# A change to a kernel

A Trainium2 kernel in Tile for eight cores. Each change is traced through the code before it is run; then its result is given, and at the end why.

## The inputs

From the reference program:

~~~python
kernel_name = 'mk_seq_preln_d1_jaxref_r4_17151c'
_drawn_inputs = setup_float32
def setup_float32(seed: int=0):
    np.random.seed(seed)
    _w = jnp.asarray
    def _L0_attn_setup():
        import jax, jax.numpy as jnp
        import numpy as np
        DIM_MODEL = 512
        DQK = 64
        DV = 64
        NUM_HEADS = 32
        NUM_GROUPS = 8
        H_PER_G = NUM_HEADS // NUM_GROUPS
        ROPE_THETA = 10000.0
        RMS_EPS = 1e-06
        def _rope(x):
            d = x.shape[-1]
            s = x.shape[-2]
            inv_freq = 1.0 / ROPE_THETA ** (jnp.arange(0, d, 2, dtype=jnp.float32) / d)
            ang = jnp.arange(s, dtype=jnp.float32)[:, None] * inv_freq[None, :]
            cos, sin = (jnp.cos(ang), jnp.sin(ang))
            x1, x2 = (x[..., :d // 2], x[..., d // 2:])
            return jnp.concatenate([x1 * cos - x2 * sin, x2 * cos + x1 * sin], axis=-1)
        key = jax.random.key(0)
        k1, k2, k3 = jax.random.split(key, 3)
        b, s = (2, 512)
        concat = NUM_HEADS * DQK + NUM_GROUPS * (DQK + DV)
        x = jax.random.normal(k1, (b, s, DIM_MODEL), dtype=jnp.float32)
        w_in = jax.random.normal(k2, (concat, DIM_MODEL), dtype=jnp.float32) * DIM_MODEL ** (-0.5)
        w_out = jax.random.normal(k3, (DIM_MODEL, NUM_HEADS * DV), dtype=jnp.float32) * (NUM_HEADS * DV) ** (-0.5)
        rms_w = jnp.ones((DIM_MODEL,), dtype=jnp.float32)
        return {'x': x, 'w_in': w_in, 'w_out': w_out, 'rms_w': rms_w}
    _L0_attn_in = _L0_attn_setup()
    def _L0_ffn_setup():
        import jax, jax.numpy as jnp
        import numpy as np
        D_MODEL = 512
        D_EXPERT = 2048
        EPS = 1e-08
        def ternary_quant(w):
            scale = jnp.mean(jnp.abs(w)) + EPS
            q = jnp.clip(jnp.round(w / scale), -1.0, 1.0) * scale
            return w + jax.lax.stop_gradient(q - w)
        key = jax.random.key(0)
        k_x, k_up, k_gate, k_down = jax.random.split(key, 4)
        std_in = 1.0 / np.sqrt(D_MODEL)
        std_exp = 1.0 / np.sqrt(D_EXPERT)
        return {'x': jax.random.normal(k_x, (4, 512, D_MODEL), dtype=jnp.float32), 'W_up': jax.random.normal(k_up, (D_EXPERT, D_MODEL), dtype=jnp.float32) * std_in, 'W_gate': jax.random.normal(k_gate, (D_EXPERT, D_MODEL), dtype=jnp.float32) * std_in, 'W_down': jax.random.normal(k_down, (D_MODEL, D_EXPERT), dtype=jnp.float32) * std_exp}
    _L0_ffn_in = _L0_ffn_setup()
    _d = {'L0_attn_x': _L0_attn_in['x'], 'L0_attn_w_in': _L0_attn_in['w_in'], 'L0_attn_w_out': _L0_attn_in['w_out'], 'L0_attn_rms_w': _L0_attn_in['rms_w'], 'L0_ffn_W_up': _L0_ffn_in['W_up'], 'L0_ffn_W_gate': _L0_ffn_in['W_gate'], 'L0_ffn_W_down': _L0_ffn_in['W_down']}
    _x0 = _d['L0_attn_x']
    _d['L0_attn_x'] = jax.random.normal(jax.random.fold_in(jax.random.key(0), 1), (1, 2048, 512), dtype=_x0.dtype)
    del _x0
    return _d
def setup_float32(seed=0):
    import zlib
    import numpy as np
    out = dict(_drawn_inputs(seed))
    spreads = {'L0_attn_rms_w': (1.0, 0.6)}
    factors = {}
    for name, (base, spread) in spreads.items():
        noise = np.random.default_rng([zlib.crc32(name.encode()), seed]).standard_normal(out[name].shape)
        drawn = base * np.exp(spread * noise) if base else spread * noise
        out[name] = jnp.asarray(drawn.astype(out[name].dtype))
    for name, factor in factors.items():
        out[name] = (out[name] * factor).astype(out[name].dtype)
    return out
def setup_inputs():
    return {k: jnp.asarray(v).astype(jnp.bfloat16) for k, v in setup_float32(0).items()}
~~~

## The kernel

This version passes the check below.

~~~python
import numpy as np
from concourse import mybir
import concourse.bass as bass
from concourse.kernels.custom_comms.mesh import tile_mesh_allgather_device, tile_mesh_alltoall_device
F = mybir.ActivationFunctionType
A = mybir.AluOpType
BF = mybir.dt.bfloat16
F32 = mybir.dt.float32
I32 = mybir.dt.int32
X = mybir.AxisListType.X
G = [list(range(8))]
CORES = ("core_a", "core_b", "hbm")
def input_shard_spec():
    return {
        "L0_attn_w_out": (None, CORES),
        "L0_ffn_W_up": (CORES, None),
        "L0_ffn_W_gate": (CORES, None),
        "L0_ffn_W_down": (None, CORES),
    }
def _tables():
    p = np.arange(128) % 64
    b0, b1, i = p // 32, (p // 16) % 2, p % 16
    f = b0 * 16 + i
    inv = 1.0 / 10000.0 ** (2.0 * f / 64.0)
    ang = np.arange(2048, dtype=np.float64)[None, :] * inv[:, None]
    cos = np.cos(ang)
    sin = np.sin(ang) * np.where(b1 == 0, -1.0, 1.0)[:, None]
    rope = np.stack([cos, sin], axis=1).astype(np.float32)
    d = b1 * 32 + b0 * 16 + i
    perm = np.zeros((64, 64), np.float32)
    perm[d[:64], p[:64]] = 1.0
    eye = np.eye(128, dtype=np.float32)
    pq = np.zeros((128, 128), np.float32)
    pq[:64, :64] = perm
    pq[64:, 64:] = perm
    pk = np.eye(128, dtype=np.float32)
    pk[:64, :64] = perm
    k = np.arange(128)[:, None]
    q = np.arange(128)[None, :]
    tri = (q >= k).astype(np.float32)
    misc = np.concatenate([eye, pq, pk, tri], axis=1)
    return rope, misc
def kernel(tc, ins, outs):
    nc = tc.nc
    x = ins["L0_attn_x"][0]
    w_in, w_out, rms = ins["L0_attn_w_in"], ins["L0_attn_w_out"], ins["L0_attn_rms_w"]
    W_up, W_gate, W_down = ins["L0_ffn_W_up"], ins["L0_ffn_W_gate"], ins["L0_ffn_W_down"]
    out = outs[0][0]
    rope_np, misc_np = _tables()
    import ml_dtypes
    rope_d = nc.inline_tensor(rope_np.astype(ml_dtypes.bfloat16), name="rope_tab")
    misc_d = nc.inline_tensor(misc_np.astype(ml_dtypes.bfloat16), name="misc_tab")
    sb = tc.sbuf_pool(name="sb", bufs=1)
    wk = tc.sbuf_pool(name="wk", bufs=2)
    with sb as sb, wk as wk, tc.psum_pool(name="pS", bufs=2) as pS, tc.psum_pool(
        name="pO", bufs=2
    ) as pO, tc.psum_pool(name="pM", bufs=2) as pM:
        woT = sb.tile([128, 8, 2, 512], BF, name="woT")
        x0, y0 = woT[:, 0:4, 0, :], woT[:, 0:4, 1, :]
        ones = sb.tile([128, 128], F32, name="ones")
        nc.vector.memset(ones[:], 1.0)
        warm = sb.tile([128, 1], F32, name="warm")
        nc.scalar.activation(warm[:], ones[:, 0:1], F.Exp)
        for h in range(2):
            eng = nc.scalar if h else nc.sync
            eng.dma_start(
                out=x0[:, 2 * h : 2 * h + 2, :],
                in_=x[256 * h : 256 * h + 256, :].rearrange("(a p) d -> p a d", p=128),
            )
        misc = sb.tile([128, 4, 128], BF, name="misc")
        nc.scalar.dma_start(out=misc[:], in_=misc_d[:, :].rearrange("p (a b) -> p a b", a=4))
        ident, permq, permk, tri = (misc[:, i, :] for i in range(4))
        pid = nc.sync.partition_id()
        xt = sb.tile([128, 2, 512], BF, name="xt")
        wi = sb.tile([128, 3, 512], BF, name="wi")
        rw = sb.tile([128, 4], BF, name="rw")
        nc.sync.dma_start(out=wi[0:64, 2, :], in_=w_in[bass.ds(pid * 64 + 2048, 64), :])
        nc.sync.dma_start(out=wi[64:128, 2, :], in_=w_in[bass.ds(pid * 64 + 2560, 64), :])
        with nc.allow_non_contiguous_dma(reason="512 values"):
            nc.scalar.dma_start(out=rw[:], in_=rms[:].rearrange("(k p) -> p k", p=128))
        nc.sync.dma_start(
            out=wi[:, 0:2, :],
            in_=w_in[bass.ds(pid * 256, 256), :].rearrange("(a p) d -> p a d", p=128),
        )
        for h in range(2):
            nc.sync.dma_start(
                out=xt[64 * h : 64 * h + 64, :, :],
                in_=x.rearrange("(i q) d -> q i d", i=2)[bass.ds(pid * 64 + 512 * h, 64), :, :],
            )
        rope = sb.tile([128, 4, 2, 512], BF, name="rope")
        wu = sb.tile([128, 2, 512], BF, name="wu")
        wg = sb.tile([128, 2, 512], BF, name="wg")
        wd = sb.tile([128, 4, 256], BF, name="wd")
        wo = sb.tile([128, 4, 256], BF, name="wo")
        k2 = sb.tile([128, 8, 128], BF, name="k2")
        vaug = sb.tile([128, 16, 65], BF, name="vaug")
        nc.gpsimd.memset(vaug[:], 1.0)
        st = sb.tile([128, 6, 6], F32, name="st")
        mv = sb.tile([128, 6, 2], F32, name="mv")
        vv = sb.tile([128, 8], F32, name="vv")
        rs = sb.tile([128, 8], F32, name="rs")
        nb = sb.tile([128, 2], F32, name="nb")
        rwf = sb.tile([128, 4], F32, name="rwf")
        xres = sb.tile([128, 2, 512], F32, name="xres")
        x3res = sb.tile([64, 512], F32, name="x3res")
        yTo = sb.tile([128, 4, 64, 4], BF, name="yTo")
        yTs = [sb.tile([128, 2, 512, 4], BF, name=f"yT{i}") for i in range(2)]
        def yT(c):
            return yTs[c // 2][:, c % 2, :, :]
        def rsqrt(dst, v, n, p=128, eng=nc.vector):
            h = wk.tile([p, n], I32, tag="rq_h")
            nc.vector.tensor_scalar(h[:], v.bitcast(I32), 1, None, A.arith_shift_right)
            g = wk.tile([p, n], I32, tag="rq_g")
            eng.tensor_scalar(g[:], h[:], -1.0, 1597463007.0, A.mult, A.add)
            cur = g[:].bitcast(F32)
            for it in range(2):
                t = wk.tile([p, n], F32, tag="rq_t")
                eng.tensor_tensor(t[:], cur, cur, op=A.mult)
                if eng is nc.vector:
                    eng.scalar_tensor_tensor(t[:], t[:], -0.5, v, A.mult, A.mult)
                else:
                    eng.tensor_tensor(t[:], t[:], v, op=A.mult)
                    eng.tensor_scalar(t[:], t[:], -0.5, 1.5, A.mult, A.add)
                nt = wk.tile([p, n], F32, tag="rq_n")
                o = dst if it == 1 else nt[:]
                if eng is nc.vector:
                    eng.scalar_tensor_tensor(o, t[:], 1.5, cur, A.add, A.mult)
                else:
                    eng.tensor_tensor(o, t[:], cur, op=A.mult)
                cur = o
        def ln_factors(a, b, v, eng):
            for i in range(a, b):
                nc.vector.bn_aggr(mv[:, i, :], st[:, i, :])
            eng.tensor_scalar(vv[:, a:b], mv[:, a:b, 1], 1.0 + 1e-6, 1e-11, A.mult, A.add)
            if v > b:
                eng.tensor_scalar(vv[:, b:v], mv[:, a:b, 1], 1e-5, None, A.add)
            rsqrt(rs[:, a:v], vv[:, a:v], v - a, eng=eng)
        def ln_first():
            for i in range(4):
                nc.vector.bn_stats(st[:, i, :], x0[:, i, :])
            ln_factors(0, 4, 4, nc.vector)
            for i in range(4):
                nc.vector.tensor_scalar(
                    y0[:, i, :], x0[:, i, :], mv[:, i, 0:1], rs[:, i : i + 1], A.subtract, A.mult
                )
            for j in range(2):
                nc.vector.bn_stats(st[:, 4 + j, :], xt[:, j, :])
            ln_factors(4, 6, 8, nc.gpsimd)
            nc.gpsimd.tensor_tensor(nb[:], mv[:, 4:6, 0], rs[:, 4:6], op=A.mult)
            nc.gpsimd.tensor_scalar(nb[:], nb[:], -1.0, None, A.mult)
            for i in range(4):
                pool, tag = (pM, "mm") if i < 2 else (pO, "O")
                pt = pool.tile([128, 4, 128], BF, tag=tag)
                for k in range(4):
                    nc.tensor.transpose(pt[:, k, :], y0[:, i, 128 * k : 128 * k + 128], ident)
                dst = yT(0)[:, 128 * i : 128 * i + 128, :].rearrange("p t k -> p k t")
                nc.scalar.activation(dst, pt[:], F.Copy)
        def warm_up(n, pool=pO, tag="O"):
            junk = pool.tile([128, 512], F32, tag=tag)
            for i in range(n):
                nc.tensor.matmul(
                    junk[:], lhsT=ident, rhs=misc[:].rearrange("p a b -> p (a b)"), start=True, stop=True
                )
        gathered = []
        def ln_own(i):
            y = wk.tile([128, 512], BF, tag="y2")
            nc.scalar.activation(
                y[:], xt[:, i, :], F.Identity, bias=nb[:, i : i + 1], scale=rs[:, 4 + i : 5 + i]
            )
            pt = pM.tile([128, 4, 128], BF, tag="mm")
            for k in range(4):
                nc.tensor.transpose(pt[:, k, :], y[:, 128 * k : 128 * k + 128], ident)
            for c in ((1,) if i == 0 else (2, 3)):
                h = 64 * (c % 2)
                gathered.append(
                    nc.scalar.activation(yTo[:, c, :, :].rearrange("p t k -> p k t"), pt[:, :, h : h + 64], F.Copy)
                )
                tile_mesh_allgather_device(
                    tc,
                    yT(c).rearrange("p (r t) k -> p r t k", r=8),
                    yTo[:, c, :, :],
                    "R p t k -> S p R t k",
                    replica_groups=G,
                    stream="y",
                )
        wqT = sb.tile([128, 4, 256], BF, name="wqT")
        wkvT = sb.tile([128, 4, 3, 64], BF, name="wkvT")
        wvT = wkvT[:, :, 2, :]
        def prep_in():
            nc.scalar.activation(rwf[:], rw[:], F.Copy)
            pk = pS.tile([128, 4, 128], BF, tag="S")
            for k in range(4):
                nc.tensor.transpose(pk[:, k, :], wi[:, 2, 128 * k : 128 * k + 128], permk)
            pq = pS.tile([128, 4, 256], BF, tag="S")
            for k in range(4):
                for a in range(2):
                    nc.tensor.transpose(
                        pq[:, k, 128 * a : 128 * a + 128], wi[:, a, 128 * k : 128 * k + 128], permq
                    )
            for k in range(4):
                nc.scalar.activation(
                    wkvT[:, k, 0:3:2, :],
                    pk[:, k, :].rearrange("p (a b) -> p a b", a=2),
                    F.Copy,
                    scale=rwf[:, k : k + 1],
                )
            nc.scalar.activation(wkvT[:, :, 1, :], wkvT[:, :, 0, :], F.Copy)
            for k in range(4):
                nc.scalar.activation(wqT[:, k, :], pq[:, k, :], F.Copy, scale=rwf[:, k : k + 1])
        def load(t, w):
            nc.sync.dma_start(out=t[:], in_=w[:, :].rearrange("(a p) d -> p a d", p=128))
        nc.sync.dma_start(out=rope[:, 0, :, :], in_=rope_d[:, :, 0:512])
        load(wu, W_up)
        load(wg, W_gate)
        load(wd, W_down)
        for c in range(1, 4):
            nc.sync.dma_start(out=rope[:, c, :, :], in_=rope_d[:, :, 512 * c : 512 * c + 512])
        load(wo, w_out)
        pend = []
        def flush():
            for e in list(pend):
                e.pop(0)()
                if not e:
                    pend.remove(e)
        def drain():
            while pend:
                flush()
        qT = sb.tile([128, 2, 2048], BF, name="qT")
        qS = sb.tile([128, 2, 2048], BF, name="qS")
        swap = [i ^ 16 for i in range(32)]
        def proj(c, m):
            cs = slice(512 * c, 512 * c + 512)
            ps = pM.tile([128, 512], F32, tag="mm")
            for k in range(4):
                w = wkvT[:, k, 0:2, :].rearrange("p a b -> p (a b)") if m == 2 else wqT[:, k, 128 * m : 128 * m + 128]
                nc.tensor.matmul(ps[:], lhsT=w, rhs=yT(c)[:, :, k], start=(k == 0), stop=(k == 3))
            def post():
                raw = wk.tile([128, 512], BF, tag="raw")
                nc.scalar.activation(raw[:], ps[:], F.Copy)
                t1 = wk.tile([128, 512], BF, tag="t1")
                t2 = wk.tile([128, 512], BF, tag="t2")
                on_dve = c == 0 and m == 0
                if not on_dve:
                    nc.gpsimd.tensor_tensor(t1[:], raw[:], rope[:, c, 0, :], op=A.mult)
                def rot():
                    sw = wk.tile([128, 512], BF, tag="sw")
                    nc.vector.stream_shuffle(sw[:].bitcast(F32), raw[:].bitcast(F32), swap)
                    if on_dve:
                        nc.vector.tensor_tensor(t1[:], raw[:], rope[:, c, 0, :], op=A.mult)
                    nc.vector.tensor_tensor(t2[:], sw[:], rope[:, c, 1, :], op=A.mult)
                def join():
                    if m == 2:
                        for par in range(2):
                            r = slice(64 * par, 64 * par + 64)
                            v1 = t1[r, :].rearrange("p (a b n) -> p a b n", a=2, b=2)[:, :, par, :]
                            v2 = t2[r, :].rearrange("p (a b n) -> p a b n", a=2, b=2)[:, :, par, :]
                            nc.vector.tensor_tensor(k2[r, 2 * c : 2 * c + 2, :], v1, v2, op=A.add)
                    else:
                        nc.vector.tensor_tensor(qT[:, m, cs], t1[:], t2[:], op=A.add)
                        eng = nc.vector if on_dve else nc.gpsimd
                        eng.tensor_copy(qS[64:128, m, cs], qT[0:64, m, cs])
                        eng.tensor_copy(qS[0:64, m, cs], qT[64:128, m, cs])
                pend.append([rot, join])
            pend.append([post])
            yield 1.05
        def kv(c):
            yield from proj(c, 2)
            yield from vproj(c)
        def vproj(c):
            pv = pM.tile([128, 4, 64], F32, tag="mm")
            for t in range(4):
                for k in range(4):
                    nc.tensor.matmul(
                        pv[:, t, :],
                        lhsT=yT(c)[:, 128 * t : 128 * t + 128, k],
                        rhs=wvT[:, k, :],
                        start=(t == 0 and k == 0),
                        stop=(k == 3),
                        skip_group_check=True,
                    )
            pend.append([lambda: nc.vector.tensor_copy(vaug[:, 4 * c : 4 * c + 4, 0:64], pv[:])])
            yield 0.55
        den = sb.tile([128, 4, 4, 4], F32, name="den")
        NT = (128, 64, 64)
        oT = [[sb.tile([128, 8, n], BF, name=f"oT{i}{p}") for p in range(2)] for i, n in enumerate(NT)]
        oR = [[sb.tile([128, 8, n], BF, name=f"oR{i}{p}") for p in range(2)] for i, n in enumerate(NT)]
        units, groups = [], []
        for c in range(4):
            for hd in range(4):
                u = dict(c=c, hd=hd)
                gs = [[(4 * c, 0, 0), (4 * c + 1, 1, 0), (4 * c + 3, 3, 384)], [(4 * c + 2, 2, 0)]]
                gs += [[(j, 0, 0), (j + 1, 0, 0)] for j in range(0, 4 * c, 2)]
                for i, g in enumerate(gs):
                    groups.append(dict(u=u, g=g, gi=i, first=i == 0, last=i == len(gs) - 1))
                units.append(u)
        osbs = {}
        def row_max(u, ntri, eyef):
            c, hd = u["c"], u["hd"]
            m, hi = hd // 2, hd % 2
            qq = (qS, qT) if hi else (qT, qS)
            nm = wk.tile([128, 4], F32, tag="nm")
            for i in range(4):
                qb = 4 * c + i
                parts = []
                for par in range(2):
                    r = slice(64 * par, 64 * par + 64)
                    pairs = (qb - par) // 2 + 1
                    parts += [(par, r, a, min(a + 4, pairs)) for a in range(0, pairs, 4)]
                pm = wk.tile([128, 4], F32, tag="pm")
                for s_, (par, r, a, b) in enumerate(parts):
                    ps = pM.tile([128, 4, 128], F32, tag="mm")
                    diag = qb % 2 == par and b == qb // 2 + 1
                    nc.tensor.matmul(
                        ps[:, 0 : b - a, :],
                        lhsT=qq[par][r, m, 128 * qb : 128 * qb + 128],
                        rhs=k2[r, a:b, :],
                        start=True,
                        stop=not diag,
                        skip_group_check=True,
                    )
                    if diag:
                        nc.tensor.matmul(
                            ps[:, b - a - 1, :], lhsT=ntri, rhs=ident, start=False, stop=True, skip_group_check=True
                        )
                    nc.vector.tensor_reduce(
                        pm[:, s_ : s_ + 1], ps[:, 0 : b - a, :].rearrange("p a b -> p (a b)"), axis=X, op=A.max
                    )
                nc.vector.tensor_reduce(nm[:, i : i + 1], pm[:, 0 : len(parts)], axis=X, op=A.max)
            nc.vector.tensor_scalar(nm[:], nm[:], -1.0, None, A.mult)
            pt = pM.tile([4, 128], F32, tag="mm")
            nc.tensor.transpose(pt[:], nm[:], eyef)
            nmT = wk.tile([4, 128], F32, tag="nmT")
            nc.vector.tensor_copy(nmT[:], pt[:])
            return nmT
        def scores(G_, exact=None):
            u, c = G_["u"], G_["u"]["c"]
            m, hi = u["hd"] // 2, u["hd"] % 2
            qq = (qS, qT) if hi else (qT, qS)
            S = pS.tile([128, 2, 512], F32, tag="S")
            for j, q0, col in G_["g"]:
                par = j % 2
                r = slice(64 * par, 64 * par + 64)
                nc.tensor.matmul(
                    S[:, par, col : col + 512 - 128 * q0],
                    lhsT=k2[r, j // 2, :],
                    rhs=qq[par][r, m, 512 * c + 128 * q0 : 512 * c + 512],
                    start=(col == 0),
                    stop=exact is None,
                    skip_group_check=True,
                )
                if exact is None:
                    continue
                nmT, ntri, eyef = exact
                for q_ in range(q0, 4):
                    cc = col + 128 * (q_ - q0)
                    o = S[:, par, cc : cc + 128]
                    if j == 4 * c + q_:
                        nc.tensor.matmul(o, lhsT=ident, rhs=ntri, start=False, stop=False, skip_group_check=True)
                    nc.tensor.matmul(
                        o,
                        lhsT=eyef[0:4, q_ : q_ + 1].to_broadcast([4, 128]),
                        rhs=nmT[:],
                        start=False,
                        stop=True,
                        skip_group_check=True,
                    )
            P = wk.tile([128, 2, 512], BF, tag="P", bufs=5)
            G_["P"] = P
            if G_["gi"] == 1:
                nc.scalar.activation(P[:, 0, 0:256], S[:, 0, 0:256], F.Exp, scale=0.125)
            else:
                nc.scalar.activation(P[:], S[:], F.Exp, scale=0.125)
        def masks(G_):
            P = G_["P"]
            if G_["gi"] == 1:
                nc.vector.tensor_tensor(P[:, 0, 0:128], P[:, 0, 0:128], tri, op=A.mult)
            elif G_["gi"] == 0:
                nc.vector.tensor_tensor(
                    P[:, :, 0:128], P[:, :, 0:128], tri.unsqueeze(1).to_broadcast([128, 2, 128]), op=A.mult
                )
                nc.vector.tensor_tensor(P[:, 1, 384:512], P[:, 1, 384:512], tri, op=A.mult)
        def values(G_):
            u, P = G_["u"], G_["P"]
            c, hd = u["c"], u["hd"]
            if G_["first"]:
                O = pO.tile([128, 4, 65], F32, tag="O")
                u["O"] = O
            O = u["O"]
            for j, q0, col in G_["g"]:
                for q_ in range(q0, 4):
                    cc = col + 128 * (q_ - q0)
                    nc.tensor.matmul(
                        O[:, q_, :],
                        lhsT=P[:, j % 2, cc : cc + 128],
                        rhs=vaug[:, j, :],
                        start=(G_["first"] and j == 4 * c and q_ == 0),
                        stop=(G_["last"] and j == G_["g"][-1][0]),
                        skip_group_check=True,
                    )
            if not G_["last"]:
                return
            if hd == 0:
                osb = wk.tile([128, 4, 256], BF, tag="osb")
                osbs[c] = osb
            osb = osbs[c]
            nc.vector.tensor_copy(den[:, c, hd, :], O[:, :, 64])
            rc = wk.tile([128, 4], F32, tag="rc")
            nc.vector.reciprocal(rc[:], den[:, c, hd, :])
            nc.vector.tensor_tensor(
                osb[:, :, 64 * hd : 64 * hd + 64],
                O[:, :, 0:64],
                rc[:].unsqueeze(2).to_broadcast([128, 4, 64]),
                op=A.mult,
            )
        def pair_out(c, p):
            osb = osbs[c]
            T = max(0, c - 1)
            pt = pM.tile([128, 4, 128], BF, tag="mm")
            for i in range(4):
                nc.tensor.transpose(pt[:, i, :], osb[:, i, 128 * p : 128 * p + 128], ident)
            def post():
                h = 64 if c == 1 else 0
                nc.vector.tensor_copy(
                    oT[T][p][:, :, h : h + 64].rearrange("p (a b) t -> p a b t", b=2),
                    pt[:].rearrange("p a (b t) -> p a b t", b=2),
                )
                if c > 0:
                    tile_mesh_alltoall_device(tc, oR[T][p][:], oT[T][p][:], replica_groups=G, stream="a")
            pend.append([post])
            yield 0.3
        ab = sb.tile([128, 3], F32, name="ab")
        abR = sb.tile([128, 8, 3], F32, name="abR")
        ab1 = sb.tile([128, 3], F32, name="ab1")
        thr = sb.tile([128, 2, 3], F32, name="thr")
        sc = sb.tile([128, 3], F32, name="sc")
        scl = sb.tile([128, 2], F32, name="scl")
        wuT = sb.tile([128, 8, 4, 256], BF, name="wuT")
        wgT = sb.tile([128, 8, 4, 256], BF, name="wgT")
        wdT = sb.tile([128, 8, 2, 512], BF, name="wdT")
        def scales(i):
            w = (wu, wg, wd)[i]
            ja = wk.tile([128, 1024], BF, tag="tg", bufs=1)
            nc.scalar.activation(ja[:], w[:].rearrange("p a b -> p (a b)"), F.Abs, accum_out=ab[:, i : i + 1])
            if i == 2:
                tile_mesh_allgather_device(
                    tc, abR[:], ab[:], "R p k -> S p R k", replica_groups=G, stream="w"
                )
        def scales2():
            nc.vector.tensor_reduce(ab1[:], abR[:].rearrange("p r k -> p k r"), axis=X, op=A.add)
            ps = pM.tile([128, 3], F32, tag="mm")
            nc.tensor.matmul(ps[:], lhsT=ones[:], rhs=ab1[:], start=True, stop=True)
            nc.vector.tensor_scalar(sc[:], ps[:], 1.0 / (2048 * 512), 1e-8, A.mult, A.add)
            nc.vector.tensor_scalar(thr[:, 0, :], sc[:], 0.5, None, A.mult)
            nc.vector.tensor_scalar(thr[:, 1, :], sc[:], -0.5, None, A.mult)
            nc.vector.tensor_scalar(scl[:, 0:1], sc[:, 0:1], -0.5, None, A.mult)
            nc.vector.tensor_tensor(scl[:, 1:2], sc[:, 1:2], sc[:, 2:3], op=A.mult)
            nc.vector.tensor_tensor(scl[:, 1:2], scl[:, 1:2], scl[:, 0:1], op=A.mult)
        def prep_wo():
            woTo = wk.tile([128, 2, 512], BF, tag="wTo")
            for a in range(2):
                pt = pM.tile([128, 4, 128], BF, tag="mm")
                for m in range(4):
                    nc.tensor.transpose(pt[:, m, :], wo[:, m, 128 * a : 128 * a + 128], ident)
                def post(a=a, pt=pt):
                    nc.vector.tensor_copy(woTo[:, a, :], pt[:].rearrange("p a b -> p (a b)"))
                    if a == 1:
                        tile_mesh_allgather_device(
                            tc, woT[:], woTo[:], "R p a m -> S p R a m", replica_groups=G, stream="w"
                        )
                pend.append([post])
                yield 0.3
        tq = []
        def ternary(i):
            w = (wu, wg, wd)[i]
            g = wk.tile([128, 1024], BF, tag="tg", bufs=1)
            wf = w[:].rearrange("p a b -> p (a b)")
            nc.vector.tensor_scalar(g[:], wf, thr[:, 0, i : i + 1], None, A.is_gt)
            nc.vector.scalar_tensor_tensor(wf, wf, thr[:, 1, i : i + 1], g[:], A.is_lt, A.subtract)
            tq.append(wf)
        def prep_ffn():
            for i, allw in enumerate((wuT, wgT, wdT)):
                pend.append([lambda: ternary(i)])
                yield -3
                drain()
                dst = wk.tile([128, 1024], BF, tag="wTo")
                for a in range(2):
                    pt = pM.tile([128, 4, 128], BF, tag="mm")
                    for k in range(4):
                        s_ = 512 * a + 128 * k if i < 2 else 256 * k + 128 * a
                        nc.tensor.transpose(pt[:, k, :], tq[i][:, s_ : s_ + 128], ident)
                    def post(a=a, pt=pt, dst=dst, i=i, allw=allw):
                        if i < 2:
                            d = dst[:].rearrange("p (k e) -> p k e", k=4)
                            nc.vector.tensor_copy(d[:, :, 128 * a : 128 * a + 128], pt[:])
                        else:
                            d = dst[:].rearrange("p (a m) -> p a m", a=2)
                            nc.vector.tensor_copy(d[:, a, :], pt[:].rearrange("p a b -> p (a b)"))
                        if a == 1:
                            pat = "R p k e -> S p R k e"
                            tile_mesh_allgather_device(tc, allw[:], d, pat, replica_groups=G, stream="w")
                    pend.append([post])
                    yield 0.3
        gat = [
            yTs[0][:].rearrange("p a t k -> p (a t k)").rearrange("p (r d) -> p r d", r=8),
            yTs[1][0:64].rearrange("p a t k -> p (a t k)").rearrange("p (r d) -> p r d", r=8),
            yTs[0][0:64].rearrange("p a t k -> p (a t k)").rearrange("p (r d) -> p r d", r=8),
        ]
        x1s = [sb.tile([n, 512], F32, name=f"x1_{i}") for i, n in enumerate(NT)]
        y2Ts = [sb.tile([128, 4, n], BF, name=f"y2T{i}") for i, n in enumerate(NT)]
        xress = [xres[:, 0, :], xres[0:64, 1, :], x3res[:]]
        def residual():
            for i in range(2):
                nc.vector.tensor_scalar(
                    xres[:, i, :], xt[:, i, :], mv[:, 4 + i, 0:1], rs[:, 6 + i : 7 + i], A.subtract, A.mult
                )
                nc.gpsimd.tensor_tensor(xres[:, i, :], xres[:, i, :], xt[:, i, :], op=A.add)
            nc.gpsimd.tensor_copy(x3res[:], xres[64:128, 1, :])
        def outproj(T):
            n = NT[T]
            x1 = x1s[T][:]
            po = pM.tile([n, 512], F32, tag="mm")
            for i in range(16):
                nc.tensor.matmul(
                    po[:],
                    lhsT=oR[T][i // 8][:, i % 8, :],
                    rhs=woT[:, i % 8, i // 8, :],
                    start=(i == 0),
                    stop=(i == 15),
                )
                if i == 3 or i == 7 or i == 11:
                    yield 1.05
            st2 = wk.tile([128, 6], F32, tag="st2")
            mv2 = wk.tile([128, 2], F32, tag="mv2")
            ve = wk.tile([128, 1], F32, tag="ve")
            r2 = wk.tile([128, 1], F32, tag="r2")
            y2 = wk.tile([128, 512], BF, tag="y2")
            def p1():
                nc.vector.tensor_tensor(x1, po[:], xress[T], op=A.add)
            def p2():
                nc.vector.bn_stats(st2[0:n, :], x1)
                nc.vector.bn_aggr(mv2[0:n, :], st2[0:n, :])
                nc.vector.tensor_scalar(ve[0:n, :], mv2[0:n, 1:2], 1e-5, None, A.add)
            def p3():
                rsqrt(r2[0:n, :], ve[0:n, :], 1, n)
            def p4():
                nc.vector.tensor_scalar(y2[0:n, :], x1, mv2[0:n, 0:1], r2[0:n, :], A.subtract, A.mult)
            pend.append([p1, p2, p3, p4])
            yield -6
            drain()
            pt = pM.tile([128, 4, n], BF, tag="mm")
            for k in range(4):
                nc.tensor.transpose(pt[:, k, :], y2[0:n, 128 * k : 128 * k + 128], ident[0:n, 0:n])
            pend.append([lambda: nc.vector.tensor_copy(y2Ts[T][:], pt[:])])
            yield 0.3
        hTs = {}
        def upgate(T, split):
            n = NT[T]
            hT = wk.tile([128, 16, n], BF, tag=f"hT{n}", bufs=1)
            hTs[T] = hT
            drain()
            per = 256 // n
            for g in range(16 // per):
                if split:
                    pair = pS.tile([128, 2, 512], F32, tag="S")
                    pu, pg = pair[:, 0, 0:256], pair[:, 1, 0:256]
                else:
                    bank = pM.tile([128, 2, 256], F32, tag="mm")
                    pu, pg = bank[:, 0, :], bank[:, 1, :]
                for dst, w in ((pu, wuT), (pg, wgT)):
                    for e in range(per):
                        et = per * g + e
                        for k in range(4):
                            nc.tensor.matmul(
                                dst[:, n * e : n * e + n],
                                lhsT=w[:, et // 2, k, 128 * (et % 2) : 128 * (et % 2) + 128],
                                rhs=y2Ts[T][:, k, :],
                                start=(e == 0 and k == 0 and (split or dst is pu)),
                                stop=(k == 3),
                                skip_group_check=True,
                            )
                th = wk.tile([128, 256], F32, tag="th")
                def p1(th=th, pu=pu):
                    nc.scalar.activation(th[:], pu, F.Tanh, scale=scl[:, 0:1])
                def p2(th=th, pu=pu, pg=pg, g=g):
                    uu = wk.tile([128, 256], BF, tag="uu")
                    nc.vector.scalar_tensor_tensor(uu[:], th[:], 1.0, pu, A.add, A.mult)
                    nc.vector.tensor_tensor(
                        hT[:, per * g : per * g + per, :].rearrange("p a b -> p (a b)"), uu[:], pg, op=A.mult
                    )
                pend.append([p1, p2])
                yield 1.05
        def down(T):
            n, hT = NT[T], hTs[T]
            drain()
            pd = pM.tile([n, 512], F32, tag="mm")
            for e in range(16):
                nc.tensor.matmul(
                    pd[:], lhsT=hT[:, e, :], rhs=wdT[:, e // 2, e % 2, :], start=(e == 0), stop=(e == 15)
                )
                if e == 3 or e == 7 or e == 11:
                    yield 1.05
            def post():
                x2 = wk.tile([128, 512], BF, tag="x2")
                nc.vector.scalar_tensor_tensor(x2[0:n, :], pd[:], scl[0:n, 1:2], x1s[T][:], A.mult, A.add)
                tile_mesh_allgather_device(tc, gat[T], x2[0:n, :], "R p d -> S p R d", replica_groups=G, stream="o")
                for h in range(n // 64):
                    c = h if T == 0 else T + 1
                    nc.sync.dma_start(
                        out=out[512 * c : 512 * c + 512, :].rearrange("(r t) d -> t r d", r=8),
                        in_=gat[T][64 * h : 64 * h + 64],
                    )
            pend.append([post])
            yield 1.05
        def q(c):
            yield from proj(c, 0)
            yield from proj(c, 1)
        def run(*gens):
            for g in gens:
                for _ in g:
                    while len(pend) > 1:
                        flush()
        fill = [
            [0, 4, kv(1)],
            [0, 6, q(1)],
            [2, 99, prep_wo()],
            [8, 19, kv(2)],
            [8, 21, q(2)],
            [14, 99, prep_ffn()],
            [24, 43, kv(3)],
            [24, 45, q(3)],
            [30, 99, outproj(0)],
            [36, 99, upgate(0, False)],
            [36, 99, down(0)],
            [54, 99, outproj(1)],
            [56, 99, upgate(1, False)],
            [56, 99, down(1)],
        ]
        n = len(groups)
        def step(i, forced):
            for t in fill:
                if t[0] <= i and (not forced or t[1] <= i):
                    while len(pend) > 1:
                        flush()
                    cost = next(t[2], None)
                    if cost is None:
                        fill.remove(t)
                        return 0.0
                    if cost < 0:
                        for o in fill[fill.index(t) :]:
                            if o is t or o[1] == 99:
                                o[0] = max(o[0], i - cost)
                        return 0.0
                    return cost
            return None
        def rate(i):
            return 0.5 if i < 24 else 0.62
        def fillers(i, credit):
            while credit > 0.5:
                cost = step(i, False)
                if cost is None:
                    return min(credit, 1.0)
                credit -= cost
            return credit
        with tc.manual_schedule(
            engines={mybir.EngineType.PE, mybir.EngineType.Activation, mybir.EngineType.DVE}
        ):
            warm_up(4)
            prep_in()
            warm_up(3)
            ln_first()
            warm_up(6, pS, "S")
            scales(0)
            run(proj(0, 2), proj(0, 0), vproj(0))
            ln_own(0)
            ln_own(1)
            drain()
            scales(1)
            scores(groups[0])
            scores(groups[1])
            masks(groups[0])
            run(proj(0, 1))
            drain()
            scales(2)
            credit = 0.0
            for i in range(n):
                if i == 10:
                    scales2()
                if i == 26:
                    residual()
                while step(i, True) is not None:
                    pass
                if i + 2 < n:
                    if groups[i + 2]["first"] and groups[i + 2]["u"]["hd"] == 0:
                        drain()
                    scores(groups[i + 2])
                flush()
                credit += rate(i)
                G_ = groups[i]
                if G_["first"]:
                    credit = fillers(i, credit)
                values(G_)
                if i + 1 < n:
                    masks(groups[i + 1])
                if G_["last"] and G_["u"]["hd"] % 2:
                    fill.insert(0, [i + 2 if i + 2 < n else i, i + 4, pair_out(G_["u"]["c"], G_["u"]["hd"] // 2)])
                credit = fillers(i, credit)
            run(*[t[2] for t in fill])
            run(outproj(2), upgate(2, True), down(2))
            drain()
        safe = wk.tile([128, 64], F32, tag="safe", bufs=1)
        cnt = wk.tile([128, 1], F32, tag="cnt", bufs=1)
        cntR = wk.tile([128, 8, 1], F32, tag="cntR", bufs=1)
        cnt1 = wk.tile([128, 1], F32, tag="cnt1", bufs=1)
        flag = wk.tile([128, 1], I32, tag="flag", bufs=1)
        dflat = den[:].rearrange("p a b c -> p (a b c)")
        nc.vector.tensor_scalar(safe[:], dflat, 1e26, None, A.is_lt)
        nc.vector.scalar_tensor_tensor(safe[:], dflat, 1e-22, safe[:], A.is_gt, A.mult)
        nc.vector.tensor_reduce(cnt[:], safe[:], axis=X, op=A.add)
        tile_mesh_allgather_device(tc, cntR[:], cnt[:], "R p k -> S p R k", replica_groups=G, stream="f")
        nc.vector.tensor_reduce(cnt1[:], cntR[:].rearrange("p r k -> p (r k)"), axis=X, op=A.add)
        pf = pM.tile([128, 1], F32, tag="mm")
        nc.tensor.matmul(pf[:], lhsT=ones[:], rhs=cnt1[:], start=True, stop=True)
        nc.vector.tensor_scalar(flag[:], pf[:], 65535.5, None, A.is_lt)
        unsafe = nc.values_load(flag[0:1, 0:1], min_val=0, max_val=1)
        with tc.If(unsafe > 0):
            ntri_t = wk.tile([128, 128], BF, tag="ntri", bufs=1)
            nc.vector.tensor_scalar(ntri_t[:], tri, -1.0, 1e30, A.add, A.mult)
            eyef = wk.tile([128, 128], F32, tag="eyef", bufs=1)
            nc.vector.tensor_copy(eyef[:], ident)
            for G_ in groups:
                u = G_["u"]
                if G_["first"]:
                    u["max"] = row_max(u, ntri_t[:], eyef[:])
                scores(G_, (u["max"], ntri_t[:], eyef[:]))
                values(G_)
                if G_["last"] and u["hd"] % 2:
                    run(pair_out(u["c"], u["hd"] // 2))
                    drain()
            for T in range(3):
                run(outproj(T), upgate(T, True), down(T))
                drain()
~~~

## The check

Each version is built for the chip and then run in the instruction-level simulator with its race detector on. The run must end, and the outputs must be finite and agree with the reference within bounds. A version can fail by a data race, a semaphore race, a deadlock, NaN or inf, wrong values, a read of memory that it has not written, or a refusal by the build. The simulator fills memory that was never written with NaN and refuses most reads of bytes that still belong to an earlier tile. Tile gives a tile its slot at its first write; tiles of one tag take their slots in the order in which the code first writes them, while other ready work may be reordered; a deadlock over slots is found when the kernel is built.

## Change 1, to the kernel above

~~~diff
--- before.py
+++ after.py
@@ -446,6 +446,7 @@
                     tc, abR[:], ab[:], "R p k -> S p R k", replica_groups=G, stream="w"
                 )
         def scales2():
+            drain()
             nc.vector.tensor_reduce(ab1[:], abR[:].rearrange("p r k -> p k r"), axis=X, op=A.add)
             ps = pM.tile([128, 3], F32, tag="mm")
             nc.tensor.matmul(ps[:], lhsT=ones[:], rhs=ab1[:], start=True, stop=True)
@@ -619,6 +620,13 @@
                 for _ in g:
                     while len(pend) > 1:
                         flush()
+        def spend(gen, cost):
+            for v in gen:
+                while len(pend) > 1:
+                    flush()
+                cost -= max(v, 0.0)
+                if cost <= 0:
+                    break
         fill = [
             [0, 4, kv(1)],
             [0, 6, q(1)],
@@ -682,30 +690,45 @@
             drain()
             scales(2)
             credit = 0.0
-            for i in range(n):
+            for i in range(0, n, 2):
                 if i == 10:
                     scales2()
                 if i == 26:
                     residual()
                 while step(i, True) is not None:
                     pass
+                for j in (i + 2, i + 3):
+                    if j < n:
+                        if groups[j]["first"] and groups[j]["u"]["hd"] == 0:
+                            drain()
+                        scores(groups[j])
+                flush()
+                masks(groups[i + 1])
+                credit = fillers(i, credit + 2 * rate(i))
+                for j in (i, i + 1):
+                    G_ = groups[j]
+                    values(G_)
+                    if G_["last"] and G_["u"]["hd"] % 2:
+                        task = pair_out(G_["u"]["c"], G_["u"]["hd"] // 2)
+                        fill.insert(0, [i + 2 if i + 2 < n else i, i + 4, task])
                 if i + 2 < n:
-                    if groups[i + 2]["first"] and groups[i + 2]["u"]["hd"] == 0:
-                        drain()
-                    scores(groups[i + 2])
+                    masks(groups[i + 2])
+            last = outproj(2)
+            rest = (v for t in fill[1:] for v in t[2])
+            run(fill[0][2])
+            drain()
+            next(last)
+            next(last)
+            spend(rest, 1.0)
+            for v in last:
                 flush()
-                credit += rate(i)
-                G_ = groups[i]
-                if G_["first"]:
-                    credit = fillers(i, credit)
-                values(G_)
-                if i + 1 < n:
-                    masks(groups[i + 1])
-                if G_["last"] and G_["u"]["hd"] % 2:
-                    fill.insert(0, [i + 2 if i + 2 < n else i, i + 4, pair_out(G_["u"]["c"], G_["u"]["hd"] // 2)])
-                credit = fillers(i, credit)
-            run(*[t[2] for t in fill])
-            run(outproj(2), upgate(2, True), down(2))
+                if v < 0:
+                    break
+            spend(rest, 3.0)
+            drain()
+            run(last)
+            run(rest)
+            run(upgate(2, True), down(2))
             drain()
         safe = wk.tile([128, 64], F32, tag="safe", bufs=1)
         cnt = wk.tile([128, 1], F32, tag="cnt", bufs=1)
~~~

### Trace

1. The diff, hunk by hunk.
- `scales2`: a `drain()` is put before its `abR` reduction and its pM "mm" tile `ps`.
- `spend(gen, cost)`: new helper that advances a generator until a cost is used, flushing while `len(pend) > 1`.
- Main loop: step 2. Scores of i+2 and i+3 (pS "S", wk "P"), one `flush()`, `masks(groups[i + 1])`, one `fillers`, `values` of i and i+1 (pO "O", `osb`), then `masks(groups[i + 2])`.
- Tail: `last = outproj(2)` is started early, `rest` chains the generators of `fill[1:]`, both share pM, then `upgate(2, True)` and `down(2)` follow.

2. Does the step of 2 cover every group? Each head has 2+2c groups, so the chunks have 8, 16, 24 and 32 groups and n = 80. Every unit has an even count, so units begin at even indices and `last` falls on odd ones. `i == 10` and `i == 26` are both visited. At i=78, j=80 and 81 fail `if j < n`, and `masks(groups[79])` is in range.

3. Is every P masked once, before its use? Group 0 is masked before the loop. At i=0 mask 1 precedes values 0 and 1, then comes mask 2. At i=2 mask 3 precedes values 2 and 3. At i=78 mask 79 runs and `i + 2 < n` stops the rest. Closed.

4. Do "S" (2 slots) and "P" (5) suffice? At i=0, S of group 2 takes the slot that exp(0) frees and S of group 3 the one that exp(1) frees; both exps are earlier on ScalarE. P0 to P3 take four slots. At i=2, P4 takes the fifth and P5 takes P0's, whose reader `values(groups[0])` is already issued. The live count stays at four. O still holds one unit at a time, since a unit's values end before the next unit's begin.

5. Are chunk inputs ready when scored? Group 8 is scored at i=6: `kv(1)` (deadline 4) and `q(1)` (6) are forced by then, and the `drain()` for j=8 issues their posts. Group 24 is scored at i=22 (deadlines 19, 21). Group 48 is scored at i=46 (43, 45). All of these j are even, so the drain precedes both scores. Closed.

6. Fillers now run before values that may be the last of a unit. Can PE wait for a pM slot whose release sits on VectorE behind the `den` copy, which itself waits for PE values? That would be a cycle: the skipped post is pending, `values` issues `nc.vector.tensor_copy(den...)`, and the post comes only at the next flush. It needs two pM tiles unreleased when a third is first written.
- `step` runs `while len(pend) > 1: flush()` first, so at most one pending entry remains. Each entry holds at most one pM tile: two `upgate` steps leave [p1,p2],[p1,p2], and the next step flushes p1,p1,p2,p2 before a new bank.
- The second holder could only be an unfinished `po` or `pd`. `down` drains before `pd`. `outproj` does not, so a `prep_ffn` or `down` post can be pending beside `po`.
- With `po` unfinished, only a `pair_out` can come in front: the projections stand earlier in `fill` and were exhausted, and later entries wait. It becomes eligible at a later iteration, and its deadline is a further one, so a `flush()` lies before it and emits the single-piece post. After it, `outproj` continues in its own bank.
- When `po` or `pd` ends beside a pending `pair_out` post, pend has two entries and is flushed before any new tile. The cycle does not form.

7. Is the same cycle possible in `scales2`? Its matmul into `ps` is followed at once by VectorE reads, and two tiles may be pending after the previous fillers. The new `drain()` issues their releases first. At i=10 no `po` exists. Closed by that line.

8. `pair_out` timing. pair_out(1,1) enters at i=22 as [24, 26], so its alltoall is issued well before `outproj(0)` (30 at the earliest). pair_out(2,1) enters at 46 as [48, 50], before 54. pair_out(3,0) enters at i=62 and is forced to exhaustion by 66. `woT` comes from `prep_wo`, whose post is drained when `prep_ffn` resumes; order in `fill` keeps it before `outproj(0)`. Negative yields push the task and all later 99 entries alike, so their order holds. `residual` at 26 precedes `p1` of `outproj(0)`.

9. Tail: which item is `fill[0]`? At i=78 values of group 79 insert pair_out(3,1) at index 0 and no step follows. `run(fill[0][2])` and `drain()` issue its alltoall before any read of `oR[2][1]`. `fill[1:]` is evaluated when the generator expression is made, so the pair is not run twice.

10. pM in the tail: `next(last)` twice writes `po` for matmuls 0 to 7, so one of two slots is held.
- `rest` in `upgate(1)`: `spend(rest, 1.0)` issues one bank (1.05) and stops. The yield after matmul 11 flushes its p1; the yield of -6 flushes its p2 and the p1 of `last`. Both slots are released. `spend(rest, 3.0)` then issues at most three banks with flushes between, and `drain()` follows.
- `rest` inside `down(1)` or `outproj(1)`: two accumulators fill both slots, and four further matmuls go to the held one. If it ends and another tile is first written, PE may wait for a post, but the next `flush()` puts that post on VectorE with nothing there behind the blocked PE work.
- If `outproj(1)` resumes past its -6, it drains before `pt`, and `upgate(1)` drains before its bank.
A `break` leaves both generators suspended because `last` and `rest` keep references. Closed.

11. Is `hT64` (bufs=1) shared safely by T=1 and T=2? `run(rest)` issues all of `down(1)` before `upgate(2, True)` writes it. `y2Ts[2]` is pending after `run(last)`, and `upgate` begins with `drain()`. `gat[2]` overlaps `gat[0]`, but is written later, by `down(2)`.

12. New operands: none; every moved instruction keeps its engine and memory, and no space is added. Two accumulation groups interleaved on PE sit in separate pM tiles. The Trainium skill's PSUM page says `first_mm` clears bits only in its own bank, so `po` keeps its partial sum.

13. No fault was found. The riskiest new access is `po` of `outproj(2)` held while `rest` writes pM; `spend(rest, 1.0)` with the flushes in `for v in last` closes it. The next riskiest is fillers before a unit's last values, closed by `while len(pend) > 1`. The forecast is a pass, with some doubt left for a slot deadlock.

Verdict before the run: it passes the check (chance of passing: 85 in 100).

### Result

The version passed the check.

## Why change 1 passed

A near version deadlocked:

~~~text
concourse.bass_interp.DeadlockException: Deadlock detected!
Tile ps_667 (needed by I-668, InstMatmult from kernel.py::451) is waiting for a slot of tag 'mm' of pool 'pM' (bufs=2); all of that tag's slots are held by ps_650, pt_645.
If the tiles on a line above must be live at the same time, raise bufs= for their tag or give some of them another tag.
Core 0, ins I-669, InstTensorScalarPtr from kernel.py::452 deadlocked waiting for instruction I-668, InstMatmult from kernel.py::451 to complete in instruction I-669
Core 0, ins I-670, InstTensorScalarPtr from kernel.py::453 deadlocked waiting for instruction I-669, InstTensorScalarPtr from kernel.py::452 to complete in instruction I-670
[cut]
~~~

From that version to this one:

~~~diff
--- before.py
+++ after.py
@@ -447,4 +447,5 @@
                 )
         def scales2():
+            drain()
             nc.vector.tensor_reduce(ab1[:], abR[:].rearrange("p r k -> p k r"), axis=X, op=A.add)
             ps = pM.tile([128, 3], F32, tag="mm")
~~~

The weakest place is `scales2()` at `i == 10`. It runs before that trip's `step` and `flush()`, and first-writes a pM "mm" tile, `ps`. By the code, `step` flushes only `while len(pend) > 1`, so the combined `fillers(i, credit + 2 * rate(i))` call of the previous trip can leave two pending posts, each holding one of the two slots.

The near version lacked only `drain()`. Its message shows this: `ps_667` waits for a slot while `ps_650` and `pt_645` hold both. I-669 then waits for I-668, and I-670 for I-669.

Likely `ps_650` is a projection bank and `pt_645` a `pair_out` or `prep_wo` transpose. The post of such a `pt` is a VectorE copy, which without the drain would be issued behind I-669. The projection's post is a ScalarE copy issued after the exps of groups 12 and 13, whose scores stand behind I-668 on PE. Neither slot could be released. The `manual_schedule` block keeps these three engines in written order in this reading.

`drain()` writes those posts before the `ab1` reduction and the matmul, so both slots are released first. The rule is the stated one: a tile gets its slot at its first write, in code order within a tag, and a slot cycle is found at build.

On a chip. No chip run of this version is shown, and a pass in the simulator leaves that open.

The trace in hindsight. The forecast was right. Step 7 decided it: it saw that two tiles could be pending before `ps`, and closed that with the added `drain()`. The near version's message confirms that the risk was real. Step 6 explained why the ordinary filler path stays within two slots. The pass settles, for the check, the slot doubts of steps 6 and 10 and the input ordering of steps 5 and 8. Which generators made `ps_650` and `pt_645` is not printed.

To carry over. When a loop is regrouped so that more deferred posts can pile up, check every direct first write of a tile outside the flushing helper, such as `ps` in `scales2`, and make sure the posts that release its tag's slots are issued before it.
